# A change to a kernel

A Trainium2 kernel in Tile. Each change is traced through the code before it is run; then its result is given, and at the end why.

## The inputs

From the reference program:

~~~python
kernel_name = 'mk_adj_seq_d4_adj_128_1134f4'
~~~

The reference program's inputs, by name, type and shape:

~~~text
x: float32 [8, 2048, 128]
adj: int32 [2048, 2048]
L0_gnn_Wq: float32 [128, 128]
L0_gnn_Wk: float32 [128, 128]
L0_gnn_Wv: float32 [128, 128]
L0_gnn_Wo: float32 [128, 128]
L0_gnn_bo: float32 [128]
L0_gnn_ln1_g: float32 [128]
L0_gnn_ln1_b: float32 [128]
L0_gnn_W1: float32 [128, 256]
L0_gnn_b1: float32 [256]
L0_gnn_W2: float32 [256, 128]
L0_gnn_b2: float32 [128]
L0_gnn_ln2_g: float32 [128]
L0_gnn_ln2_b: float32 [128]
L1_gnn_Wq: float32 [128, 128]
L1_gnn_Wk: float32 [128, 128]
L1_gnn_Wv: float32 [128, 128]
L1_gnn_Wo: float32 [128, 128]
L1_gnn_bo: float32 [128]
L1_gnn_ln1_g: float32 [128]
L1_gnn_ln1_b: float32 [128]
L1_gnn_W1: float32 [128, 256]
L1_gnn_b1: float32 [256]
L1_gnn_W2: float32 [256, 128]
L1_gnn_b2: float32 [128]
L1_gnn_ln2_g: float32 [128]
L1_gnn_ln2_b: float32 [128]
L2_gnn_W: float32 [128, 128]
L2_gnn_a_src: float32 [128]
L2_gnn_a_dst: float32 [128]
L2_gnn_ln_gamma: float32 [128]
L2_gnn_ln_beta: float32 [128]
L3_gnn_W: float32 [128, 128]
L3_gnn_a_src: float32 [128]
L3_gnn_a_dst: float32 [128]
L3_gnn_ln_gamma: float32 [128]
L3_gnn_ln_beta: float32 [128]
~~~

## The kernel

This version passes the check below. Parts that the changes do not touch are left out, as marked.

~~~python
from contextlib import ExitStack
import concourse.bass as bass
import concourse.tile as tile
from concourse import mybir
from concourse.masks import make_identity
from concourse._compat import with_exitstack
F32 = mybir.dt.float32
F16 = mybir.dt.float16
BF16 = mybir.dt.bfloat16
FP8 = mybir.dt.float8e4
I32 = mybir.dt.int32
AF = mybir.ActivationFunctionType
ALU = mybir.AluOpType
AX = mybir.AxisListType
P = 128
B, N, D = 8, 2048, 128
NT = N // P
NH = 8
HD = 16
FF = 256
NEG = -1e30
CLAMP = 1e29
EPS = 1e-5
SLOPE = 0.2
NB = 8
CHUNK = 4 * NB * (D + 1)
KVB = 6
AHEAD = 3
SCALED = 2
BASE, MANY, FOLD = 28, 16, 2
CAPS = [BASE + FOLD, 23, 21, 20, 19, 18, 18, 17, 16, 16, 15, 14, 14, 13, 12, 11]
SEG = 128
BINS = 64
SUM_MIN, SUM_MAX = 1e-25, 1e30
def split(s, n):
    k = -(-s // n)
    return [s // k + (i < s % k) for i in range(k)]
def pieces(t, n):
    res, k = [], 0
    for m in split(CAPS[t] if t > 0 else BASE, n):
        res.append((k, m, False))
        k += m
    if t == 0:
        res.insert(1, (BASE, FOLD, True))
    return res
@with_exitstack
def sparse_path(ctx: ExitStack, tc: tile.TileContext, ins: dict, out: bass.AP, flag: bass.AP):
    nc = tc.nc
    const = ctx.enter_context(tc.tile_pool(name="const", bufs=1))
    work = ctx.enter_context(tc.tile_pool(name="work", bufs=2))
    small = ctx.enter_context(tc.tile_pool(name="small", bufs=2))
    dram = ctx.enter_context(tc.tile_pool(name="dram", bufs=1, space=bass.MemoryType.DRAM))
    pacc = ctx.enter_context(tc.tile_pool(name="pacc", bufs=2, space=bass.MemoryType.PSUM))
    pw = ctx.enter_context(tc.tile_pool(name="pw", bufs=1, space=bass.MemoryType.PSUM))
    pm = ctx.enter_context(tc.tile_pool(name="pm", bufs=3, space=bass.MemoryType.PSUM))
    def misc():
        return pm.tile([P, 512], F32, tag="m", name="m")
    ident = const.tile([P, P], F32, name="ident")
    make_identity(nc, ident)
    ident_bf = const.tile([P, P], BF16, name="ident_bf")
    nc.vector.tensor_copy(ident_bf, ident)
    ones_bf = const.tile([P, P], BF16, name="ones_bf")
    nc.vector.memset(ones_bf, 1.0)
    center = const.tile([P, P], F32, name="center")
    nc.vector.tensor_scalar_add(center, ident, -1.0 / P)
    onesc = const.tile([P, 1], F32, name="onesc")
    nc.vector.memset(onesc, 1.0)
    half = const.tile([P, 4], F32, name="half")
    nc.vector.memset(half, -0.5)
    spread = const.tile([P, P], F32, name="spread")
# ... lines 71 to 74 left out
    merge = const.tile([P, P], F32, name="merge")
# ... lines 76 to 79 left out
    group = const.tile([P, P // MANY], F32, name="group")
# ... lines 81 to 83 left out
    eps = const.tile([P, 1], F32, name="eps")
    nc.vector.memset(eps, (EPS / D) ** 0.5)
    iota1 = const.tile([P, N], F16, name="iota1")
    nc.gpsimd.iota(iota1, [[1, N]], base=1, channel_multiplier=0, allow_small_or_imprecise_dtypes=True)
    node = const.tile([P, NT], F32, name="node")
    nc.gpsimd.iota(node, [[P, NT]], base=0, channel_multiplier=1, allow_small_or_imprecise_dtypes=True)
    bufs = [const.tile([P, CHUNK], F32, name=f"kv{i}") for i in range(KVB)]
    turn = [-1]
    def buffer():
        turn[0] += 1
        return bufs[turn[0] % KVB]
    kept = [dram.tile([P, B * P], F32, name=f"kept{t}") for t in range(NT)]
    perm = const.tile([P, NT], I32, name="perm")
    lists = const.tile([P, sum(CAPS)], I32, name="lists")
    lmask = const.tile([P, sum(CAPS)], F32, name="lmask")
    lmask_bf = const.tile([P, sum(CAPS)], BF16, name="lmask_bf")
    first = [sum(CAPS[:t]) for t in range(NT)]
    s_own = const.tile([P, NT, B], F32, name="s_own")
    over = const.tile([P, 2, NT], F32, name="over")
    found = dram.tile([N, N // SEG * 8], F32, name="found")
    dmin = const.tile([P, 4, NT], F32, name="dmin")
    dmax = const.tile([P, 4, NT], F32, name="dmax")
    pair = pw.tile([P, 512], F32, name="pair")
    def load(name, shape, src=None):
        t = const.tile(shape, F32, name=f"w_{name}")
        nc.scalar.dma_start(t, ins[name] if src is None else src)
        return t
    spare = [0, work.tile([P, NB * 2 * D], F32, tag="rows", name="spare", bufs=1)]
    def line(n):
        if spare[0] + n > NB * 2 * D:
            spare[:] = [0, work.tile([P, B, D], F32, tag="xn", name="spare1", bufs=1)]
            spare[1] = spare[1].rearrange("p b d -> p (b d)")
        spare[0] += n
        return spare[1][:1, spare[0] - n : spare[0]]
    def row(name, n):
        t = line(n)
        nc.scalar.dma_start(t, ins[name].rearrange("p a b -> p (a b)") if n > D else ins[name])
        return t
    W = {}
# ... lines 123 to 132 left out
    for l in (2, 3):
        W[l] = {
            "h": const.tile([P, D + 2], F32, name=f"w_L{l}_h"),
# ... lines 136 to 140 left out
    last_g = const.tile([P, D], F32, name="last_g")
    last_b = const.tile([P, D], F32, name="last_b")
# ... lines 143 to 146 left out
    def parts(row, k):
        n = row.shape[-1]
        t = const.tile([P, n], BF16, name=f"parts_{k}")
        nc.vector.memset(t, 0.0)
        for i in range(3):
            h = part.bitcast(BF16)[:, :n]
            nc.vector.tensor_copy(h, row)
            nc.vector.tensor_copy(t[32 * i : 32 * i + 1, :], h)
            if i < 2:
                nc.vector.tensor_sub(row, row, h)
        return t
    def fold(w, gain, offset_col, columns):
        pr = pair
        nc.tensor.matmul(pr[:1, :columns], offset_col, w[:, :columns], start=True, stop=True)
        yield
        r = line(columns)
        nc.vector.tensor_copy(r, pr[:1, :columns])
        nc.vector.tensor_scalar_mul(w[:, :columns], w[:, :columns], gain)
        return r
    def centered(w):
        m = small.tile([P, 1], F32, tag="mean", name="mean")
        m = m[: w.shape[0], :]
        nc.vector.tensor_reduce(m, w, axis=AX.X, op=ALU.add)
        nc.vector.tensor_scalar_mul(m, m, -1.0 / D)
        nc.vector.tensor_scalar_add(w, w, m)
    def residual(gain, k):
        t = const.tile([P, P], F32, name=f"res_{k}")
        nc.vector.tensor_scalar_mul(t, center, gain)
        return t
# ... lines 176 to 221 left out
    def width(l):
        return NB * (2 * D if l < 2 else D + 1)
    tables = [dram.tile([N, width(l)], F32, name=f"table{l}") for l in range(4)]
    x_rows = ins["x_nodes"]
    def state_tile():
        return work.tile([P, B, P], F32, tag="xT", name="xT", bufs=3)
    def load_state(t):
        xT = state_tile()
        nc.sync.dma_start(xT.rearrange("p b n -> p (b n)"), kept[t])
        return xT
    def gather(l, at, dst):
        nc.gpsimd.indirect_dma_start(
            out=dst, out_offset=None, in_=tables[l][:, :],
            in_offset=bass.IndirectOffsetOnAxis(ap=lists[:, at : at + 1], axis=0),
            bounds_check=N - 1, oob_is_err=False,
        )
    def transpose4(src):
        pt = misc()
        for j in range(4):
            nc.tensor.transpose(pt[:, j * P : (j + 1) * P], src[:, j, :], ident)
        return pt.rearrange("p (b c) -> p b c", c=P)
    def fetch_state(t, box):
        x = work.tile([P, B, D], F32, tag="xn", name="xs", bufs=1)
        nc.gpsimd.indirect_dma_start(
            out=x.rearrange("p b d -> p (b d)"), out_offset=None, in_=x_rows,
            in_offset=bass.IndirectOffsetOnAxis(ap=perm[:, t : t + 1], axis=0),
        )
        box["x"] = state_tile()
        for _ in range(3):
            yield
        for i in range(0, B, 4):
            pt = transpose4(x[:, i : i + 4, :])
            yield
            nc.scalar.copy(box["x"][:, i : i + 4, :], pt)
        box["ready"] = True
        yield
    def find_lists(t):
        every = work.tile([P, N // SEG * 8], F32, tag="cand", name="cand", bufs=3)
        nc.gpsimd.indirect_dma_start(
            out=every, out_offset=None, in_=found,
            in_offset=bass.IndirectOffsetOnAxis(ap=perm[:, t : t + 1], axis=0),
        )
        for _ in range(12):
            yield
        s = CAPS[t] if t > 0 else BASE + FOLD * (P // MANY)
        rounds = s // 8 + 1
        top = small.tile([P, 48], F32, tag="top", name="top")
        for r in range(rounds):
            nc.vector.max(top[:, 8 * r : 8 * r + 8], every)
            if r + 1 < rounds:
                nc.vector.match_replace(every, top[:, 8 * r : 8 * r + 8], every, 0.0)
            if r % 3 == 2:
                yield
        nc.vector.tensor_copy(over[:, 1, t : t + 1], top[:, s : s + 1])
        if t == 0:
            few = small.tile([P, 1], F32, tag="few", name="few", bufs=1)
            nc.vector.tensor_single_scalar(few, node[:, 0:1], float(MANY), op=ALU.is_ge)
            nc.vector.scalar_tensor_tensor(
                over[:, 1, 0:1], top[:, BASE : BASE + 1], few, over[:, 1, 0:1],
                op0=ALU.mult, op1=ALU.max,
            )
            pf = misc()[:, : s - BASE]
            nc.tensor.matmul(pf, spread, top[:, BASE:s], start=True, stop=True)
            own = small.tile([P, P // MANY, FOLD], F32, tag="own", name="own", bufs=1)
            nc.vector.tensor_mul(
                own, pf.rearrange("p (g i) -> p g i", i=FOLD),
                group[:, :, None].to_broadcast([P, P // MANY, FOLD]),
            )
            s = CAPS[0]
            nc.vector.tensor_reduce(
                top[:, BASE:s], own.rearrange("p g i -> p i g"), axis=AX.X, op=ALU.add
            )
        sl = slice(first[t], first[t] + s)
        nc.vector.tensor_scalar(lmask[:, sl], top[:, :s], 0.0, NEG, op0=ALU.is_equal, op1=ALU.mult)
        nc.vector.tensor_copy(lmask_bf[:, sl], lmask[:, sl])
        far = small.tile([P, 48], F32, tag="far", name="far")
        nc.vector.tensor_scalar(
            far[:, :s], top[:, :s], 0.0, float(2 * N), op0=ALU.is_equal, op1=ALU.mult
        )
        nc.vector.scalar_tensor_tensor(
            lists[:, sl], top[:, :s], -1.0, far[:, :s], op0=ALU.add, op1=ALU.add
        )
        yield
    def reciprocal_sums(l, t, w, columns, folded):
        sums = small.tile([P, columns], F32, tag="sums", name="sums")
        n = CAPS[t] if t > 0 else BASE
        nc.vector.tensor_reduce(
            sums, w[:, :n, :].rearrange("p s c -> p c s"), axis=AX.X, op=ALU.add
        )
        if t == 0:
            ps = misc()[:, :columns]
            for i in range(FOLD):
                nc.tensor.matmul(ps, merge, folded[:, i, :], start=i == 0, stop=i == FOLD - 1)
            nc.vector.tensor_add(sums, sums, ps)
        nc.vector.tensor_reduce(dmin[:, l, t : t + 1], sums, axis=AX.X, op=ALU.min)
        nc.vector.tensor_reduce(dmax[:, l, t : t + 1], sums, axis=AX.X, op=ALU.max)
        nc.vector.reciprocal(sums, sums)
        return sums
    def normed(z, dst):
        yield
        ss = small.tile([P, 4], F32, tag="ss", name="ss", bufs=3)
# ... lines 323 to 327 left out
        rs = small.tile([P, 4], F32, tag="rs", name="rs", bufs=3)
# ... lines 329 to 333 left out
        yield
    def put_rows(l, t, rows):
        nc.gpsimd.indirect_dma_start(
            out=tables[l][:, :],
            out_offset=bass.IndirectOffsetOnAxis(ap=perm[:, t : t + 1], axis=0),
            in_=rows[:, : width(l)], in_offset=None,
        )
    def project(l, i, xT, rows, t):
        w = W[l]
        if l < 2:
            for h in range(0, 4, 2):
                pp = misc().rearrange("p (b c) -> p b c", c=2 * D)
                if w["bias"] is not None:
                    nc.tensor.matmul(
                        pp, ones_bf, w["bias"][:, None, D:].to_broadcast([P, 2, 2 * D]),
                        start=True, stop=False, skip_group_check=True,
                    )
                for j in range(2):
                    nc.tensor.matmul(
                        pp[:, j, :], xT[:, i + h + j, :], w["qkv"][:, D:],
                        start=w["bias"] is None and j == 0, stop=True, skip_group_check=True,
                    )
                yield
                at = (i + h) * 2 * D
                nc.scalar.copy(rows[:, at : at + 512], pp.rearrange("p b c -> p (b c)"))
        else:
            pp = misc().rearrange("p (b c) -> p b c", c=D)
            nc.tensor.matmul(
                pp, ones_bf, w["bias"][:, None, :D].to_broadcast([P, 4, D]),
                start=True, stop=False, skip_group_check=True,
            )
            ps = misc()[:, :8].rearrange("p (b c) -> p b c", c=2)
            for j in range(4):
                nc.tensor.matmul(
                    pp[:, j, :], xT[:, i + j, :], w["h"][:, :D],
                    start=False, stop=True, skip_group_check=True,
                )
            nc.tensor.matmul(
                ps, ones_bf, w["bias"][:, None, D:].to_broadcast([P, 4, 2]),
                start=True, stop=False, skip_group_check=True,
            )
            for j in range(4):
                nc.tensor.matmul(
                    ps[:, j, :], xT[:, i + j, :], w["h"][:, D:], start=False, stop=True,
                    skip_group_check=True,
                )
            yield
            nc.scalar.copy(rows[:, i * D : (i + 4) * D], pp.rearrange("p b c -> p (b c)"))
            nc.scalar.copy(rows[:, NB * D + i : NB * D + i + 4], ps[:, :, 0])
            nc.scalar.copy(s_own[:, t, i : i + 4], ps[:, :, 1])
    def state_done(l, t, box):
        box["halves"] = box.get("halves", 0) + 1
        if box["halves"] == 2:
            nc.sync.dma_start(kept[t], box["x"].rearrange("p b n -> p (b n)"))
            put_rows(l + 1, t, box["rows"])
    def attention_begin(l, t, box):
        wt = W[l]
        while "ready" not in box:
            yield
        xT = box["x"]
        if t == 0:
            qf = work.tile([P, NB, D], F32, tag="q", name="qf")
        box["q"] = q = work.tile([P, NB, D], F32, tag="q", name="q")
        for i in range(0, NB, 4):
            pq = misc().rearrange("p (b c) -> p b c", c=D)
            if wt["bias"] is not None:
                nc.tensor.matmul(
                    pq, ones_bf, wt["bias"][:, None, :D].to_broadcast([P, 4, D]),
                    start=True, stop=False, skip_group_check=True,
                )
            for j in range(4):
                nc.tensor.matmul(
                    pq[:, j, :], xT[:, i + j, :], wt["qkv"][:, :D],
                    start=wt["bias"] is None and j == 0, stop=True, skip_group_check=True,
                )
            yield
            nc.scalar.copy(q[:, i : i + 4, :], pq)
        box["asked"] = True
        yield
        if t == 0:
            box["qf"] = qf
            for i in range(0, NB, 4):
                pq = misc()
                nc.tensor.matmul(
                    pq, spread, q[:, i : i + 4, :].rearrange("p b d -> p (b d)"), start=True, stop=True
                )
                yield
                nc.scalar.copy(qf[:, i : i + 4, :].rearrange("p b d -> p (b d)"), pq)
            yield
    def attention_chunk(l, c):
        box, t, k, ns = c["box"], c["t"], c["k"], c["ns"]
        if k == 0:
            box["acc"] = pacc.tile([P, NB // 4, 512], F32, tag="acc", name="acc")
            box["w"] = work.tile([P, max(CAPS), NB * NH], F32, tag="w", name="w", bufs=1)
# ... lines 428 to 432 left out
        sc = small.tile([P, 2, NB * NH], F32, tag="sc", name="sc", bufs=3)
# ... lines 434 to 442 left out
        yield
        vv = kv[:, :, :, D:].rearrange("p s b (j h) -> p (s b) j h", h=NH)
        nc.vector.tensor_mul(
            vv, vv,
            w[:, k : k + ns, :].rearrange("p s (b h) -> p (s b) h", h=NH)[:, :, None, :]
            .to_broadcast([P, ns * NB, HD, NH]),
        )
        yield
        for i in range(ns):
            for j in range(NB // 4):
                nc.tensor.matmul(
                    acc[:, j, :], merge if c["folded"] else ident, kv[:, i, 4 * j : 4 * j + 4, D:],
                    start=k + i == 0, stop=c["last"] and i == ns - 1,
                )
            yield
    def sums(l, t, box):
        folded = box["w"][:, BASE:, :] if l < 2 else box.get("wf")
        box["r"] = reciprocal_sums(l, t, box["w"], NB * (NH if l < 2 else 1), folded)
    def outputs(l, t, box):
        r, acc = box["r"], box["acc"]
        box["o"] = o = work.tile([P, NB, D], F32, tag="o", name="o", bufs=1)
        if l < 2:
            nc.vector.tensor_mul(
                o.rearrange("p b (j h) -> p b j h", h=NH),
                acc.rearrange("p a (b j h) -> p (a b) j h", j=HD, h=NH),
                r.rearrange("p (b h) -> p b h", h=NH)[:, :, None, :].to_broadcast([P, NB, HD, NH]),
            )
        else:
            nc.vector.tensor_mul(
                o, acc.rearrange("p a (b c) -> p (a b) c", c=D),
                r[:, :, None].to_broadcast([P, NB, D]),
            )
        if l < 3:
            box["rows"] = work.tile([P, NB * 2 * D], F32, tag="rows", name="rows", bufs=1)
    def attention_tail(l, t, box, i):
        wt = W[l]
        xT = box["x"]
        oT = work.tile([P, 4, P], F32, tag="oT", name="oT")
        pt = transpose4(box["o"][:, i : i + 4, :])
        yield
        nc.scalar.copy(oT, pt)
        yield
        z = misc().rearrange("p (b c) -> p b c", c=D)
# ... lines 486 to 497 left out
        n1 = work.tile([P, 4, D], F32, tag="n", name="n1")
        yield from normed(z, n1)
        n1T = work.tile([P, 4, P], F32, tag="nT", name="n1T")
# ... lines 501 to 504 left out
        hT = work.tile([P, 2, 4, P], F32, tag="hT", name="hT", bufs=1)
# ... lines 506 to 532 left out
        n2 = work.tile([P, 4, D], F32, tag="n", name="n2")
        yield from normed(y, n2)
        pt = transpose4(n2)
        yield
        nc.scalar.copy(xT[:, i : i + 4, :], pt)
        yield
        yield from project(l + 1, i, xT, box["rows"], t)
        yield
        state_done(l, t, box)
    def gat_chunk(l, c):
        box, t, k, ns = c["box"], c["t"], c["k"], c["ns"]
        if k == 0:
            box["acc"] = pacc.tile([P, NB // 4, 512], F32, tag="acc", name="acc")
            at, n = (0 if t % 2 == 0 else 512 - NB * CAPS[t]), CAPS[t]
            box["w"] = pair[:, at : at + NB * n].rearrange("p (s b) -> p s b", b=NB)
        acc, w = box["acc"], box["w"]
        hs = c["buf"]
        e = misc()[:, : ns * NB].rearrange("p (s b) -> p s b", b=NB)
        at = first[t] + k
        nc.tensor.matmul(
            e, ident_bf, lmask_bf[:, at : at + ns, None].to_broadcast([P, ns, NB]),
            start=True, stop=False,
        )
        nc.tensor.matmul(
            e, spread if c["folded"] else ident, s_own[:, t, None, :].to_broadcast([P, ns, NB]),
            start=False, stop=False,
        )
        nc.tensor.matmul(e, ident, hs[:, :, NB * D :], start=False, stop=True)
        wc = w[:, k : k + ns, :]
        wa = small.tile([P, 4, NB], F32, tag="wa", name="wa")
        wb = small.tile([P, 4, NB], F32, tag="wb", name="wb")
        nc.scalar.activation(wa[:, :ns, :], e, AF.Exp)
        nc.scalar.activation(wb[:, :ns, :], e, AF.Exp, scale=SLOPE)
        yield
        nc.vector.tensor_max(wc, wa[:, :ns, :], wb[:, :ns, :])
        if c["folded"]:
            box["wf"] = small.tile([P, FOLD, NB], F32, tag="wf", name="wf", bufs=1)
            nc.vector.tensor_max(box["wf"], wa[:, :ns, :], wb[:, :ns, :])
        ws = small.tile([P, 4, SCALED], F32, tag="ws", name="ws")
        nc.vector.tensor_max(
            ws[:, :ns, :], wa[:, :ns, NB - SCALED :], wb[:, :ns, NB - SCALED :]
        )
        yield
        hv = hs[:, :, : NB * D].rearrange("p s (b c) -> p s b c", b=NB)
        nv = NB - SCALED
        nc.vector.tensor_mul(
            hv[:, :, :nv, :], hv[:, :, :nv, :], wc[:, :, :nv, None].to_broadcast([P, ns, nv, D])
        )
        for i in range(ns):
            for b in range(nv, NB):
                nc.scalar.mul(hv[:, i, b, :], hv[:, i, b, :], ws[:, i, b - nv : b - nv + 1])
        yield
        left = -(-ns // 2)
        if ns > 1:
            nc.vector.tensor_add(hv[:, : ns - left], hv[:, : ns - left], hv[:, left:ns])
        yield
        for i in range(left):
            for j in range(NB // 4):
                nc.tensor.matmul(
                    acc[:, j, :], merge if c["folded"] else ident, hv[:, i, 4 * j : 4 * j + 4, :],
                    start=k + i == 0, stop=c["last"] and i == left - 1,
                )
        yield
    def gat_tail(l, t, box, i):
        wt = W[l]
        xT = box["x"]
# ... lines 599 to 611 left out
        n2 = work.tile([P, 4, D], F32, tag="n", name="n2")
        yield from normed(y, n2)
        if l == 2:
            pt = transpose4(n2)
            yield
            nc.scalar.copy(xT[:, i : i + 4, :], pt)
            yield
            yield from project(3, i, xT, box["rows"], t)
            yield
            state_done(l, t, box)
        else:
            for _ in range(4):
                yield
# ... lines 625 to 627 left out
            nc.gpsimd.indirect_dma_start(
                out=out[i // 4],
                out_offset=bass.IndirectOffsetOnAxis(ap=perm[:, t : t + 1], axis=0),
                in_=n2.rearrange("p b d -> p (b d)"), in_offset=None,
            )
    def start():
        adj = [bufs[3 + i // 2][:, i % 2 * N : (i % 2 + 1) * N].bitcast(I32) for i in range(6)]
        xs = [bufs[0][:, i * B * D : (i + 1) * B * D] for i in range(4)]
        xTs = [bufs[1][:, i * B * D : (i + 1) * B * D] for i in range(4)]
# ... lines 637 to 639 left out
        falling = small.tile([P, BINS], F16, tag="falling", name="falling", bufs=1)
# ... lines 641 to 644 left out
        earlier = small.tile([P, P], BF16, tag="earlier", name="earlier", bufs=1)
# ... lines 646 to 648 left out
        steps = small.tile([P, NT + 1], F32, tag="steps", name="steps", bufs=1)
# ... lines 650 to 652 left out
        def load_adj(t):
            if t < NT:
                nc.sync.dma_start(adj[t % 6], ins["adj"][t * P : (t + 1) * P, :])
        def load_x(t):
            if t < NT:
                nc.sync.dma_start(xs[t % 4], x_rows[t * P : (t + 1) * P, :])
        def turned(t):
            return xTs[t % 4].rearrange("p (b n) -> p b n", n=P)
        def turn_x(t):
            if t >= NT:
                return
            xn = xs[t % 4].rearrange("p (b d) -> p b d", d=D)
            for i in range(0, B, 4):
                nc.scalar.copy(turned(t)[:, i : i + 4, :], transpose4(xn[:, i : i + 4, :]))
            load_x(t + 4)
        def first_rows(t):
            xT = turned(t)
            for i in range(0, B, 4):
                for _ in project(0, i, xT, tops[t % 2], t):
                    pass
            nc.scalar.dma_start(tables[0][t * P : (t + 1) * P, :], tops[t % 2])
        none = small.tile([P, NT], F32, tag="none", name="none", bufs=1)
        left = small.tile([P, NT], F32, tag="left", name="left", bufs=1)
        same = small.tile([P, NT, BINS], BF16, tag="same", name="same", bufs=1)
        more = small.tile([P, NT, BINS], BF16, tag="more", name="more", bufs=1)
        places = pacc.tile([P, NT, BINS], F32, tag="acc", name="places")
        hb = NT // 2
        def add(lhsT, rhs, a, b):
            for i in range(0, NT, hb):
                lo, hi = max(a, i), min(b, i + hb)
                if lo < hi:
                    nc.tensor.matmul(
                        places[:, lo:hi, :], lhsT, rhs[:, None, :].to_broadcast([P, hi - lo, BINS]),
                        start=False, stop=False, skip_group_check=True,
                    )
        nil = small.tile([P, 1], F32, tag="nil", name="nil", bufs=1)
        nc.vector.memset(nil, 0.0)
        zero = small.tile([P, BINS], BF16, tag="zero", name="zero", bufs=1)
# ... lines 691 to 696 left out
        def zeros(src, dst):
            junk = work.tile([P, src.shape[-1]], BF16, tag="o", name="junk", bufs=1)
            nc.scalar.activation(junk, src, AF.Relu, bias=onesc, scale=-1.0, accum_out=dst)
        def neighbours(t):
            val = work.tile([P, N], F16, tag="val", name="val")
# ... lines 702 to 706 left out
            cand = work.tile([P, N // SEG, 8], F32, tag="cand", name="cand", bufs=3)
# ... lines 708 to 712 left out
        def count(t):
            d = small.tile([P, 1], F32, tag="d", name="d")
            nc.vector.tensor_scalar_max(d, none[:, t : t + 1], float(N - BINS + 1))
            nc.vector.tensor_scalar(same[:, t], falling, d, None, op0=ALU.is_equal)
            nc.vector.tensor_scalar(more[:, t], falling, d, None, op0=ALU.is_gt)
            add(ones_bf, more[:, t], 0, NT)
            add(earlier, same[:, t], t, t + 1)
            add(ones_bf, same[:, t], t + 1, NT)
# ... lines 721 to 741 left out
        rank = small.tile([P, NT], F32, tag="rank", name="rank", bufs=1)
        nc.vector.tensor_reduce(rank, picked, axis=AX.X, op=ALU.add)
# ... lines 744 to 748 left out
        lo1 = small.tile([P, NT], F32, tag="lo1", name="lo1", bufs=1)
# ... lines 750 to 754 left out
        both = small.tile([P, NT, 2, NT], BF16, tag="both", name="both", bufs=1)
# ... lines 756 to 760 left out
        for t in range(NT):
            low = small.tile([P, P], BF16, tag="low", name="low", bufs=3)
# ... lines 763 to 767 left out
        part1 = small.tile([P, NT], F32, tag="part1", name="part1", bufs=1)
        nc.vector.tensor_copy(part1, pn[:, :NT])
        nc.vector.tensor_add(perm, part1, pn[:, NT : 2 * NT])
        nc.vector.scalar_tensor_tensor(
            over[:, 0, :], left, float(N - N // SEG * 8), none, op0=ALU.add, op1=ALU.subtract
        )
        for i in (3, 4, 5):
            nc.scalar.copy(bufs[i], nil.to_broadcast([P, CHUNK]))
    threads = []
    tails = []
    pace = [1.0, 0.0]
    def advance(group):
        for g in list(group):
            if next(g, 0) == 0:
                group.remove(g)
    def slot():
        advance(threads)
        pace[1] += pace[0]
        while pace[1] >= 1:
            pace[1] -= 1
            advance(tails)
    def drain():
        while threads or tails:
            advance(threads)
            advance(tails)
    def tail(l, t, box, chunks_left):
        while tails:
            advance(tails)
        stages = (28, 28, 18, 20)[l]
        pace[:] = [max(1.0, stages / (3 * max(chunks_left, 1))), 0.0]
        def rest():
            for _ in range(2 if l < 2 else 3):
                yield
            outputs(l, t, box)
            part = attention_tail if l < 2 else gat_tail
            tails.append(part(l, t, box, 0))
            tails.append(later(3, lambda: part(l, t, box, 4)))
            yield
        tails.append(rest())
    def later(n, make):
        for _ in range(n):
            yield
        yield from make()
    def layer(l):
        boxes = [{} for _ in range(NT)]
        att = l < 2
        per = 2 if att else 4
        chunks = []
# ... lines 816 to 820 left out
        def fetch(c):
            if c >= n:
                return
            c = chunks[c]
            c["buf"] = buffer()[:, : c["ns"] * width(l)].rearrange("p (s c) -> p s c", s=c["ns"])
            for i in range(c["ns"]):
                gather(l, first[c["t"]] + c["k"] + i, c["buf"][:, i])
        def state(t):
            if t < NT:
                if l == 0:
                    threads.append(fetch_state(t, boxes[t]))
                else:
                    boxes[t].update(x=load_state(t), ready=True)
        def begin(t):
            if att:
                threads.append(attention_begin(l, t, boxes[t]))
        if l == 0:
            threads.append(find_lists(0))
            state(0)
            drain()
        for i in range(AHEAD):
# ... lines 842 to 850 left out
        def go(i, times=1):
            if 0 <= i < n:
                for _ in range(times):
                    next(run[i], None)
        def is_last(i):
            return 0 <= i < n and chunks[i]["last"]
        def end(i):
            t = chunks[i]["t"]
            left = len(pieces(t + 1, per)) if t + 1 < NT else 1
            tail(l, t, chunks[i]["box"], left)
            state(t + 2)
        if not att:
            go(0)
        for i in range(n + 2):
            fetch(i + AHEAD)
            if i < n and chunks[i]["k"] == 0:
                t = chunks[i]["t"]
                if l == 0 and t + 2 < NT:
                    threads.append(find_lists(t + 2))
                if t == 0:
                    state(1)
                while att and "asked" not in chunks[i]["box"]:
                    advance(threads)
            if i + 2 < n and chunks[i + 2]["k"] == 0:
                begin(chunks[i + 2]["t"])
            if att:
                go(i - 2)
# ... lines 878 to 899 left out
        drain()
# ... lines 901 to 904 left out
    ok = small.tile([P, 4], F32, tag="ok", name="ok", bufs=1)
    nc.vector.tensor_reduce(ok[:, 0:1], dmin.rearrange("p a b -> p (a b)"), axis=AX.X, op=ALU.min)
    nc.vector.tensor_reduce(ok[:, 1:2], dmax.rearrange("p a b -> p (a b)"), axis=AX.X, op=ALU.max)
    nc.vector.tensor_reduce(ok[:, 2:3], over.rearrange("p a b -> p (a b)"), axis=AX.X, op=ALU.max)
    nc.vector.tensor_single_scalar(ok[:, 0:1], ok[:, 0:1], SUM_MIN, op=ALU.is_ge)
    nc.vector.tensor_single_scalar(ok[:, 1:2], ok[:, 1:2], SUM_MAX, op=ALU.is_le)
    nc.vector.tensor_single_scalar(ok[:, 2:3], ok[:, 2:3], 0.0, op=ALU.is_le)
    nc.vector.tensor_mul(ok[:, 0:1], ok[:, 0:1], ok[:, 1:2])
    nc.vector.tensor_mul(ok[:, 0:1], ok[:, 0:1], ok[:, 2:3])
    pk = misc()
    nc.tensor.matmul(pk[:1, :1], ok[:, 0:1], onesc, start=True, stop=True)
    bad = small.tile([1, 1], I32, tag="bad", name="bad", bufs=1)
    nc.vector.tensor_scalar(bad, pk[:1, :1], -1.0, float(P), op0=ALU.mult, op1=ALU.add)
    nc.sync.dma_start(flag, bad)
@with_exitstack
def general_path(ctx: ExitStack, tc: tile.TileContext, ins: dict, outs: list):
    nc = tc.nc
    x_in, adj = ins["x"], ins["adj"]
    B, N, D = x_in.shape
    NT = N // P
    CH = 512
    NCH = N // CH
    TPC = CH // P
    const = ctx.enter_context(tc.tile_pool(name="const", bufs=1))
    work = ctx.enter_context(tc.tile_pool(name="work", bufs=1))
    small = ctx.enter_context(tc.tile_pool(name="small", bufs=2))
    ps = ctx.enter_context(tc.tile_pool(name="ps", bufs=3, space=bass.MemoryType.PSUM))
    po = ctx.enter_context(tc.tile_pool(name="po", bufs=2, space=bass.MemoryType.PSUM))
    def big_psum():
        return ps.tile([P, 2, CH], F32, tag="s", name="s")
    ident = const.tile([P, P], F32, name="ident")
    make_identity(nc, ident)
    ident_bf = const.tile([P, P], BF16, name="ident_bf")
    nc.vector.tensor_copy(ident_bf, ident)
    ident_neg = const.tile([P, P], BF16, name="ident_neg")
    nc.vector.tensor_scalar_mul(ident_neg, ident, NEG)
    sel = const.tile([P, 4, 32], F32, name="sel")
# ... lines 942 to 945 left out
    one_col = const.tile([P, 1], F32, name="one_col")
# ... lines 947 to 949 left out
    one_row = const.tile([P, 256], F32, name="one_row")
    nc.vector.memset(one_row, 0.0)
    nc.vector.memset(one_row.rearrange("p (h r) -> p h r", r=32)[:, :, HD : HD + 1], 1.0)
    ones1 = const.tile([1, P], F32, name="ones1")
    nc.vector.memset(ones1, 1.0)
    half = const.tile([P, NT], F32, name="half")
    nc.vector.memset(half, -0.5)
    def load_x(b):
        xt = work.tile([P, NT, D], F32, tag="x", name=f"x{b}", bufs=2)
        nc.sync.dma_start(xt, x_in[b].rearrange("(t p) d -> p t d", p=P))
        return xt
    x_next = load_x(0)
    def bcast(name):
        t = const.tile([P, D], F32, name=name)
        src = ins[name]
        nc.gpsimd.dma_start(
            t, bass.AP(tensor=src.tensor, offset=src.offset, ap=[[0, P], [1, D]])
        )
        return t
    def attn_weights(l):
        w = {}
        for k in ("Wq", "Wk", "Wv"):
            t = const.tile([P, 256], F32, name=f"L{l}_{k}")
# ... lines 973 to 978 left out
        wo = const.tile([P, 2, D], F32, name=f"L{l}_Wo")
# ... lines 980 to 987 left out
        FF = ins[f"L{l}_gnn_W1"].shape[1]
        w["W1"] = const.tile([P, FF], F32, name=f"L{l}_W1")
        nc.gpsimd.dma_start(w["W1"], ins[f"L{l}_gnn_W1"])
        w["W2"] = const.tile([P, FF // P, D], F32, name=f"L{l}_W2")
# ... lines 992 to 994 left out
        w["b1"] = const.tile([P, FF // P], F32, name=f"L{l}_b1")
# ... lines 996 to 999 left out
        w["b2"] = const.tile([1, D], F32, name=f"L{l}_b2")
# ... lines 1001 to 1004 left out
    def gat_weights(l):
        w = {"W": const.tile([P, D], F32, name=f"L{l}_W")}
        nc.gpsimd.dma_start(w["W"], ins[f"L{l}_gnn_W"])
        w["a"] = const.tile([P, 2], F32, name=f"L{l}_a")
        for i, k in enumerate(("a_src", "a_dst")):
            nc.gpsimd.dma_start(w["a"][:, i : i + 1], ins[f"L{l}_gnn_{k}"][:, None])
        for k in ("ln_gamma", "ln_beta"):
            w[k] = bcast(f"L{l}_gnn_{k}")
        return w
    W = {0: attn_weights(0), 1: attn_weights(1), 2: gat_weights(2), 3: gat_weights(3)}
    mask_n = const.tile([P, NT, N], FP8, name="mask_n")
    mask_t = const.tile([P, NT, N], FP8, name="mask_t")
    for t in range(NT):
        a = work.tile([P, 2, 1024], I32, tag="qt" if t % 2 else "kt", name="adj_i")
        nc.sync.dma_start(a, adj[t * P : (t + 1) * P, :].rearrange("p (a b) -> p a b", a=2))
        m = work.tile([P, N], BF16, tag="p", name="mask_bf", bufs=6)
# ... lines 1021 to 1024 left out
        pt = ps.tile([P, NT, P], BF16, tag="s", name="mask_tp")
# ... lines 1026 to 1030 left out
    def layer_norm(xc, k, g, b):
        st = small.tile([P, k, 6], F32, tag="st", name="st")
        mv = small.tile([P, k, 2], F32, tag="mv", name="mv")
# ... lines 1034 to 1036 left out
        rs = small.tile([P, k], F32, tag="rs", name="rs")
# ... lines 1038 to 1046 left out
    def transposed(x):
        xT = work.tile([P, N], F32, tag="xT", name="xT")
        for q in range(2):
            pt = big_psum().rearrange("p a b -> p (a b)")
            for i in range(8):
                nc.tensor.transpose(pt[:, i * P : (i + 1) * P], x[:, 8 * q + i, :], ident)
            nc.any.tensor_copy(xT[:, q * 1024 : (q + 1) * 1024], pt)
        return xT
    def attention(x, w):
        xT = transposed(x)
        qT = work.tile([P, 2, N], F32, tag="qt", name="qT")
        kT = work.tile([P, 2, N], F32, tag="kt", name="kT")
        v = work.tile([P, NT, 256], F32, tag="v", name="v")
# ... lines 1060 to 1099 left out
        pm = work.tile([P, NT, NH, NCH], F32, tag="pm", name="pm")
# ... lines 1101 to 1109 left out
        nm = small.tile([P, NT, NH], F32, tag="nm", name="nm", bufs=1)
        nc.vector.tensor_reduce(nm, pm, axis=AX.X, op=ALU.max, negate=True)
        for g in range(2):
            aug = work.tile([P, NT, 4, 32], F32, tag="xT", name="aug")
# ... lines 1114 to 1126 left out
        def tail(c, oT):
            rec = work.tile([P, 2, CH], F32, tag="rec", name="rec")
            pb = big_psum()
            for g in range(2):
                nc.tensor.matmul(
                    pb[:, g, :], sel.rearrange("p a b -> p (a b)"), oT[:, g, :],
                    start=True, stop=True,
                )
            nc.vector.reciprocal(rec, pb)
            nc.vector.tensor_mul(oT, oT, rec)
            yield
            xc = x[:, c * TPC : (c + 1) * TPC, :]
            pz = po.tile([P, TPC, D], F32, tag="o", name="pz")
            for i in range(TPC):
                for g in range(2):
                    nc.tensor.matmul(
                        pz[:, i, :], oT[:, g, i * P : (i + 1) * P], w["Wo"][:, g, :],
                        start=g == 0, stop=g == 1,
                    )
            nc.vector.tensor_add(xc, xc, pz)
            layer_norm(xc, TPC, w["ln1_g"], w["ln1_b"])
            yield
            pt = po.tile([P, CH], F32, tag="o", name="pt")
            for i in range(TPC):
                nc.tensor.transpose(pt[:, i * P : (i + 1) * P], xc[:, i, :], ident)
            x1T = work.tile([P, CH], F32, tag="x1T", name="x1T")
            nc.vector.tensor_copy(x1T, pt)
            yield
            ph = big_psum()
            hT = work.tile([P, 2, CH], F32, tag="hT", name="hT")
            for f in range(2):
                nc.tensor.matmul(
                    ph[:, f, :], w["W1"][:, f * P : (f + 1) * P], x1T, start=True, stop=True
                )
                nc.vector.tensor_scalar(
                    hT[:, f, :], ph[:, f, :], w["b1"][:, f : f + 1], 0.0,
                    op0=ALU.add, op1=ALU.max,
                )
            yield
            py = po.tile([P, TPC, D], F32, tag="o", name="py")
            for i in range(TPC):
                for f in range(2):
                    nc.tensor.matmul(
                        py[:, i, :], hT[:, f, i * P : (i + 1) * P], w["W2"][:, f, :],
                        start=f == 0, stop=False,
                    )
                nc.tensor.matmul(py[:, i, :], ones1, w["b2"], start=False, stop=True)
            nc.vector.tensor_add(xc, xc, py)
            layer_norm(xc, TPC, w["ln2_g"], w["ln2_b"])
        def times_v(acc, g, mt, pr):
            for j in range(4):
                nc.tensor.matmul(
                    acc[32 * j : 32 * j + 32, :],
                    v[:, mt, g * P + 32 * j : g * P + 32 * j + 32], pr[j // 2][:, j % 2, :],
                    start=mt == 0, stop=mt == NT - 1, tile_position=(0, 32 * j),
                )
        ending = None
        late = None
        for c in range(NCH):
            oT = work.tile([P, 2, CH], F32, tag="oT", name="oT", bufs=2)
            for g in range(2):
                acc = po.tile([P, CH], F32, tag="o", name="acc")
                for mt in range(NT):
                    tiles = scores(kT, qT, mt * P, c * CH, g, mask_t[:, mt, c * CH : (c + 1) * CH])
                    pr = []
                    for i in range(2):
                        e = work.tile([P, 2, CH], F32, tag="p", name="e", bufs=6)
# ... lines 1194 to 1209 left out
    def gat(x, w):
        xT = transposed(x)
        pair = work.tile([P, 2, N], F32, tag="qt", name="hT_row")
        rows = work.tile([P, 2, N], F32, tag="kt", name="rows")
        h = work.tile([P, NT, D + 1], F32, tag="v", name="h")
# ... lines 1215 to 1232 left out
        s = small.tile([P, 2, NT], F32, tag="s_col", name="s_col")
        pp = po.tile([P, NT, 2], F32, tag="o", name="ps_col")
# ... lines 1235 to 1239 left out
        def as_row(dst, col):
            for q in range(2):
                pr = big_psum().rearrange("p a b -> p (a b)")
                for i in range(8):
                    t = 8 * q + i
                    nc.tensor.transpose(
                        pr[:, i * P : (i + 1) * P], col[:, t : t + 1].to_broadcast([P, P]), ident
                    )
                nc.any.tensor_copy(dst[:, q * 1024 : (q + 1) * 1024], pr)
        as_row(row_s, s[:, 1, :])
        mj = small.tile([P, NT, 2], F32, tag="mj", name="mj", bufs=1)
        for t in range(NT):
            for q in range(2):
                sl = slice(q * 1024, (q + 1) * 1024)
                z = work.tile([P, 1024], F32, tag="p", name="z", bufs=6)
# ... lines 1255 to 1258 left out
        m = small.tile([P, NT], F32, tag="m", name="m", bufs=1)
        nc.vector.tensor_reduce(m, mj, axis=AX.X, op=ALU.max)
        nc.vector.tensor_scalar_max(m, m, -CLAMP)
        nc.vector.tensor_add(m, m, s[:, 0, :])
        lm = small.tile([P, NT], F32, tag="lm", name="lm", bufs=1)
        nc.vector.scalar_tensor_tensor(lm, m, SLOPE, m, op0=ALU.mult, op1=ALU.max)
        ca = small.tile([P, NT], F32, tag="ca", name="ca", bufs=1)
        nc.vector.tensor_sub(ca, s[:, 0, :], lm)
        cb = small.tile([P, NT], F32, tag="cb", name="cb", bufs=1)
# ... lines 1268 to 1272 left out
        s02 = small.tile([P, NT], F32, tag="s02", name="s02")
        nc.vector.tensor_scalar_mul(s02, s[:, 1, :], SLOPE)
        HW = 1024
        for q in range(N // HW):
            sl = slice(q * HW, (q + 1) * HW)
            acc = [big_psum().rearrange("p a (b c) -> p a b c", b=2) for _ in range(2)]
            for mt in range(NT):
                e = work.tile([P, HW], F32, tag="p", name="eb", bufs=6)
# ... lines 1281 to 1296 left out
            for k in range(2):
                a = acc[k].rearrange("p a b c -> p (a b) c")
                r = small.tile([P, 4], F32, tag="r", name="r")
# ... lines 1300 to 1318 left out
_ATTN = ("Wq", "Wk", "Wv", "Wo", "bo", "ln1_g", "ln1_b", "W1", "b1", "W2", "b2", "ln2_g", "ln2_b")
_GAT = ("W", "a_src", "a_dst", "ln_gamma", "ln_beta")
_INS = (
# ... lines 1322 to 1331 left out
        def heads_last(m):
            return m.reshape(D, NH, HD).transpose(0, 2, 1).reshape(D, D)
# ... lines 1334 to 1346 left out
def kernel(**inputs):
# ... lines 1348 to 1353 left out
    for name, a in laid.items():
        arrays[f"in_{name}_dram"] = a
        aps[name] = nc.dram_tensor(
            f"in_{name}_dram", a.shape, mybir.dt.from_np(a.dtype), kind="ExternalInput"
        ).ap()
    outs = [
        nc.dram_tensor(f"out_{i}_dram", [N, 4 * D], F32, kind="ExternalOutput").ap()
        for i in range(B // 4)
    ]
    with tile.TileContext(nc) as tc:
        with tc.tile_pool(name="flag", bufs=1, space=bass.MemoryType.DRAM) as fp:
            flag = fp.tile([1, 1], I32, name="flag")
# ... lines 1366 to 1372 left out
    return np.ascontiguousarray(np.concatenate(halves, axis=0))
~~~

## The check

Each version is built for the chip and then run in the instruction-level simulator with its race detector on. The run must end, and the outputs must be finite and agree with the reference within bounds. A version can fail by a data race, a semaphore race, a deadlock, NaN or inf, wrong values, a read of memory that it has not written, or a refusal by the build. The simulator fills memory that was never written with NaN and refuses most reads of bytes that still belong to an earlier tile. Tile gives a tile its slot at its first write; tiles of one tag take their slots in the order in which the code first writes them, while other ready work may be reordered; a deadlock over slots is found when the kernel is built.

## Change 1, to the kernel above

~~~diff
--- before.py
+++ after.py
@@ -302,6 +302,13 @@
             lists[:, sl], top[:, :s], -1.0, far[:, :s], op0=ALU.add, op1=ALU.add
         )
         yield
+    def folded_sums(w, box):
+        columns = w.shape[-1]
+        ps = misc()[:, :columns]
+        for i in range(FOLD):
+            nc.tensor.matmul(ps, merge, w[:, i, :], start=i == 0, stop=i == FOLD - 1)
+        box["folded"] = small.tile([P, columns], F32, tag="folded", name="folded", bufs=1)
+        nc.scalar.copy(box["folded"], ps)
     def reciprocal_sums(l, t, w, columns, folded):
         sums = small.tile([P, columns], F32, tag="sums", name="sums")
         n = CAPS[t] if t > 0 else BASE
@@ -309,10 +316,7 @@
             sums, w[:, :n, :].rearrange("p s c -> p c s"), axis=AX.X, op=ALU.add
         )
         if t == 0:
-            ps = misc()[:, :columns]
-            for i in range(FOLD):
-                nc.tensor.matmul(ps, merge, folded[:, i, :], start=i == 0, stop=i == FOLD - 1)
-            nc.vector.tensor_add(sums, sums, ps)
+            nc.vector.tensor_add(sums, sums, folded)
         nc.vector.tensor_reduce(dmin[:, l, t : t + 1], sums, axis=AX.X, op=ALU.min)
         nc.vector.tensor_reduce(dmax[:, l, t : t + 1], sums, axis=AX.X, op=ALU.max)
         nc.vector.reciprocal(sums, sums)
@@ -448,6 +452,8 @@
             .to_broadcast([P, ns * NB, HD, NH]),
         )
         yield
+        if c["folded"]:
+            folded_sums(w[:, BASE:, :], box)
         for i in range(ns):
             for j in range(NB // 4):
                 nc.tensor.matmul(
@@ -456,8 +462,7 @@
                 )
             yield
     def sums(l, t, box):
-        folded = box["w"][:, BASE:, :] if l < 2 else box.get("wf")
-        box["r"] = reciprocal_sums(l, t, box["w"], NB * (NH if l < 2 else 1), folded)
+        box["r"] = reciprocal_sums(l, t, box["w"], NB * (NH if l < 2 else 1), box.get("folded"))
     def outputs(l, t, box):
         r, acc = box["r"], box["acc"]
         box["o"] = o = work.tile([P, NB, D], F32, tag="o", name="o", bufs=1)
@@ -472,8 +477,10 @@
                 o, acc.rearrange("p a (b c) -> p (a b) c", c=D),
                 r[:, :, None].to_broadcast([P, NB, D]),
             )
-        if l < 3:
+    def rows_of(box):
+        if "rows" not in box:
             box["rows"] = work.tile([P, NB * 2 * D], F32, tag="rows", name="rows", bufs=1)
+        return box["rows"]
     def attention_tail(l, t, box, i):
         wt = W[l]
         xT = box["x"]
@@ -536,7 +543,7 @@
         yield
         nc.scalar.copy(xT[:, i : i + 4, :], pt)
         yield
-        yield from project(l + 1, i, xT, box["rows"], t)
+        yield from project(l + 1, i, xT, rows_of(box), t)
         yield
         state_done(l, t, box)
     def gat_chunk(l, c):
@@ -559,8 +566,8 @@
         )
         nc.tensor.matmul(e, ident, hs[:, :, NB * D :], start=False, stop=True)
         wc = w[:, k : k + ns, :]
-        wa = small.tile([P, 4, NB], F32, tag="wa", name="wa")
-        wb = small.tile([P, 4, NB], F32, tag="wb", name="wb")
+        wa = small.tile([P, 4, NB], F32, tag="wa", name="wa", bufs=3)
+        wb = small.tile([P, 4, NB], F32, tag="wb", name="wb", bufs=3)
         nc.scalar.activation(wa[:, :ns, :], e, AF.Exp)
         nc.scalar.activation(wb[:, :ns, :], e, AF.Exp, scale=SLOPE)
         yield
@@ -568,7 +575,7 @@
         if c["folded"]:
             box["wf"] = small.tile([P, FOLD, NB], F32, tag="wf", name="wf", bufs=1)
             nc.vector.tensor_max(box["wf"], wa[:, :ns, :], wb[:, :ns, :])
-        ws = small.tile([P, 4, SCALED], F32, tag="ws", name="ws")
+        ws = small.tile([P, 4, SCALED], F32, tag="ws", name="ws", bufs=3)
         nc.vector.tensor_max(
             ws[:, :ns, :], wa[:, :ns, NB - SCALED :], wb[:, :ns, NB - SCALED :]
         )
@@ -586,6 +593,8 @@
         if ns > 1:
             nc.vector.tensor_add(hv[:, : ns - left], hv[:, : ns - left], hv[:, left:ns])
         yield
+        if c["folded"]:
+            folded_sums(box["wf"], box)
         for i in range(left):
             for j in range(NB // 4):
                 nc.tensor.matmul(
@@ -616,7 +625,7 @@
             yield
             nc.scalar.copy(xT[:, i : i + 4, :], pt)
             yield
-            yield from project(3, i, xT, box["rows"], t)
+            yield from project(3, i, xT, rows_of(box), t)
             yield
             state_done(l, t, box)
         else:
@@ -773,28 +782,35 @@
         )
         for i in (3, 4, 5):
             nc.scalar.copy(bufs[i], nil.to_broadcast([P, CHUNK]))
+    def verdict():
+        ok = small.tile([P, 4], F32, tag="ok", name="ok", bufs=1)
+        nc.vector.tensor_reduce(ok[:, 0:1], dmin.rearrange("p a b -> p (a b)"), axis=AX.X, op=ALU.min)
+        nc.vector.tensor_reduce(ok[:, 1:2], dmax.rearrange("p a b -> p (a b)"), axis=AX.X, op=ALU.max)
+        nc.vector.tensor_reduce(ok[:, 2:3], over.rearrange("p a b -> p (a b)"), axis=AX.X, op=ALU.max)
+        nc.vector.tensor_single_scalar(ok[:, 0:1], ok[:, 0:1], SUM_MIN, op=ALU.is_ge)
+        nc.vector.tensor_single_scalar(ok[:, 1:2], ok[:, 1:2], SUM_MAX, op=ALU.is_le)
+        nc.vector.tensor_single_scalar(ok[:, 2:3], ok[:, 2:3], 0.0, op=ALU.is_le)
+        nc.vector.tensor_mul(ok[:, 0:1], ok[:, 0:1], ok[:, 1:2])
+        nc.vector.tensor_mul(ok[:, 0:1], ok[:, 0:1], ok[:, 2:3])
+        pk = misc()
+        nc.tensor.matmul(pk[:1, :1], ok[:, 0:1], onesc, start=True, stop=True)
+        bad = small.tile([1, 1], I32, tag="bad", name="bad", bufs=1)
+        nc.vector.tensor_scalar(bad, pk[:1, :1], -1.0, float(P), op0=ALU.mult, op1=ALU.add)
+        nc.sync.dma_start(flag, bad)
     threads = []
     tails = []
-    pace = [1.0, 0.0]
     def advance(group):
         for g in list(group):
             if next(g, 0) == 0:
                 group.remove(g)
     def slot():
         advance(threads)
-        pace[1] += pace[0]
-        while pace[1] >= 1:
-            pace[1] -= 1
-            advance(tails)
+        advance(tails)
     def drain():
         while threads or tails:
             advance(threads)
             advance(tails)
-    def tail(l, t, box, chunks_left):
-        while tails:
-            advance(tails)
-        stages = (28, 28, 18, 20)[l]
-        pace[:] = [max(1.0, stages / (3 * max(chunks_left, 1))), 0.0]
+    def tail(l, t, box):
         def rest():
             for _ in range(2 if l < 2 else 3):
                 yield
@@ -856,8 +872,7 @@
             return 0 <= i < n and chunks[i]["last"]
         def end(i):
             t = chunks[i]["t"]
-            left = len(pieces(t + 1, per)) if t + 1 < NT else 1
-            tail(l, t, chunks[i]["box"], left)
+            tail(l, t, chunks[i]["box"])
             state(t + 2)
         if not att:
             go(0)
@@ -897,25 +912,13 @@
                 if is_last(i - 2):
                     end(i - 2)
                 slot()
+        if l == 3:
+            verdict()
         drain()
     with tc.manual_schedule():
         start()
         for l in range(4):
             layer(l)
-    ok = small.tile([P, 4], F32, tag="ok", name="ok", bufs=1)
-    nc.vector.tensor_reduce(ok[:, 0:1], dmin.rearrange("p a b -> p (a b)"), axis=AX.X, op=ALU.min)
-    nc.vector.tensor_reduce(ok[:, 1:2], dmax.rearrange("p a b -> p (a b)"), axis=AX.X, op=ALU.max)
-    nc.vector.tensor_reduce(ok[:, 2:3], over.rearrange("p a b -> p (a b)"), axis=AX.X, op=ALU.max)
-    nc.vector.tensor_single_scalar(ok[:, 0:1], ok[:, 0:1], SUM_MIN, op=ALU.is_ge)
-    nc.vector.tensor_single_scalar(ok[:, 1:2], ok[:, 1:2], SUM_MAX, op=ALU.is_le)
-    nc.vector.tensor_single_scalar(ok[:, 2:3], ok[:, 2:3], 0.0, op=ALU.is_le)
-    nc.vector.tensor_mul(ok[:, 0:1], ok[:, 0:1], ok[:, 1:2])
-    nc.vector.tensor_mul(ok[:, 0:1], ok[:, 0:1], ok[:, 2:3])
-    pk = misc()
-    nc.tensor.matmul(pk[:1, :1], ok[:, 0:1], onesc, start=True, stop=True)
-    bad = small.tile([1, 1], I32, tag="bad", name="bad", bufs=1)
-    nc.vector.tensor_scalar(bad, pk[:1, :1], -1.0, float(P), op0=ALU.mult, op1=ALU.add)
-    nc.sync.dma_start(flag, bad)
 @with_exitstack
 def general_path(ctx: ExitStack, tc: tile.TileContext, ins: dict, outs: list):
     nc = tc.nc
~~~

### Trace

1. The hunks in order.
   - `folded_sums` is new: a `misc()` PSUM tile (tag "m", 3 slots), `FOLD` matmuls, and a ScalarE copy into `small` tag "folded", bufs=1.
   - `reciprocal_sums` adds the SBUF tile `folded` in place of its own PSUM product.
   - `attention_chunk` and `gat_chunk` call `folded_sums` in the folded chunk; `sums` passes `box.get("folded")`.
   - `outputs` no longer makes `rows`; `rows_of(box)` makes it at `project`.
   - Tags wa, wb and ws go from 2 to 3 slots.
   - The verdict lines move into `verdict()`, called before layer 3's `drain()`.
   - `pace` goes; `slot()` advances the tails exactly once.
   - `tail` loses `while tails: advance(tails)` and its argument; `end` is adapted.

2. `folded_sums`: are the bytes written first? In layers 0 and 1 `w[:, BASE:, :]` is slots 28 and 29 of `w`. `pieces(0, n)` inserts `(28, 2, True)` at position 1, so the folded chunk covers exactly them. The printed multiply in that chunk reads `w[:, k : k + ns, :]` with k=28, ns=2, so w is already in use there. Columns are 64, and the output is [128, 64] fp32, 256 bytes in one bank. In layers 2 and 3 `box["wf"]` is written by `tensor_max` two yields earlier, with 8 columns. Start on i=0 and stop on i=1 form a closed group in a fresh bank. ScalarE may read PSUM. These operands are legal.

3. Does `folded` exist when read? `reciprocal_sums` reads it only for t == 0, and the folded chunk is second of tile 0, ahead of the last chunk. The shape [P, 64] or [P, 8] matches `sums`. One slot is reused once per layer, after the previous layer's `sums(…, 0, …)`. Closed.

4. wa, wb, ws growth: 128 + 128 + 32 bytes per partition, plus 256 for "folded". This is small; the total cannot be formed, because many allocations are left out.

5. `verdict()` before `drain()`: it reads `dmin`, `dmax`, `over`. Their writers are `reciprocal_sums`, `find_lists` and `start`. `rest()` calls `outputs` and appends the two halves, and never calls `sums`; no tail writes them. The call of `sums` is in left-out lines of `layer`; `outputs` needs `box["r"]`. If the loop calls it beside the last chunk, all are written before the verdict. `misc()` there is an ordinary rotation. No fault is shown.

6. `rows` lazily, bufs=1: with overlapping tails, is tile t's rows read after tile t+1 first writes its own? `state_done` of t reads it at the second half's end, and t+1's first half reaches `project` about a whole chunk run later. Both halves of one tile share one box entry. The order appears preserved. `o` likewise is read at the first stage of each half, early in the tail. These two tags suit overlap.

7. The removed loop `while tails: advance(tails)` guaranteed that tile t-1's tail had been completely issued before tile t's tail and, after it in `end`, before `state(t + 2)`. What rests on that guarantee? `state_tile()` has tag "xT", bufs=3. Tile t's x is used by its tail through `nc.scalar.copy(xT[:, i : i + 4, :], pt)`, `project`, and finally `nc.sync.dma_start(kept[t], box["x"]…)` in `state_done`. At `end(t)`, x[t] is needed, x[t+1] was made at `end(t-1)`, and `state(t + 2)` makes a third. The slot it takes is x[t-1]'s. So x[t-1] must be finished by then.

8. Is it finished without the loop? Tail t-1 now gets one advance per slot. The removed code gives the figures: `stages = (28, 28, 18, 20)[l]` against `3 * chunks_left` slots. Layer 1, per=2:
   - t=1: CAPS 23, 12 chunks, 36 slots, above 28. Done in time.
   - t=7: CAPS 17, 9 chunks, 27 slots, borderline.
   - t=8: CAPS 16, 8 chunks, 24 slots. Four stages remain.
   - t=13: CAPS 13, 7 chunks, 21 slots. Seven stages remain, and `state(15)` still runs.
   Earlier the pace was 28/24 or 28/21 there, and the loop finished any remainder.

9. The figure 28 is an estimate, so layer 2 is counted from printed yields alone. `rest()` yields 3 times, and the 4th advance runs `outputs` and appends both halves. `advance` iterates a copy, so half 0 starts at the 5th. `later(3, …)` yields at 5, 6, 7 and starts half 4 at the 8th. `gat_tail` for l == 2 has at least two yields in `normed`, one after `transpose4`, one after the copy, one in `project`, and one before `state_done`: six. So `state_done` is reached no earlier than advance 14, and left-out yields only raise that. Layer 2 has per=4: t=11, 12 and 13 have CAPS 14, 14, 13, giving 4 chunks and about 12 slots. 12 is below 14. At `end(11)`, tail 10 is therefore not finished. The number of `slot()` calls per chunk is in left-out lines; the factor 3 comes from the removed pace formula.

10. What happens then, with t=11 in layer 2 (or earlier with five chunks, 15 slots against 18)? `state(13)` calls `load_state(13)`, whose first write is `nc.sync.dma_start(xT…, kept[13])`. The three slots hold x[10], x[11], x[12]. The load must wait for x[10]'s release, which depends on all its accessors. The last of these is `nc.sync.dma_start(kept[10], …)`, issued later in the code and on the same queue, inside `tc.manual_schedule()`. The load is ahead of the store in the sync queue, and waits on it. Could reordering save it? The schedule is stated to be manual, so the order follows the code. That closes a cycle over slots.

11. Could layer 0 fail first? `fetch_state` writes box["x"] with a ScalarE copy some five thread advances after `end(t)`. With 7 chunks (t=11 to 13), 21 + 5 = 26 is below 28, so a ScalarE copy into x[t+2] may stand ahead of tail t-1's last ScalarE copies. Whether the consequence is the same in kind is not traced here.

12. Weighing: the folded sums, the lazy rows and the verdict hold on the printed lines. The lost drain leaves four live state tiles for three slots where chunk runs are short. A cycle over slots is found while building, before any value is compared. The remaining doubt is the left-out slot count per chunk. The forecast is a deadlock over tag "xT".

Verdict before the run: it deadlocks (chance of passing: 17 in 100).

### Result

The version deadlocked.

~~~text
DeadlockException: Deadlock detected!
Tile xT_10632 (needed by I-10633, InstDMACopy from kernel.py::230) is waiting for a slot of tag 'xT' (without tag= or offset=, a tile's tag is its name) of pool 'work' (bufs=3); all of that tag's slots are held by xT_10300, xT_9596, xT_9951.
If the tiles on a line above must be live at the same time, raise bufs= for their tag or give some of them another tag.
  line 1366, in kernel: with tile.TileContext(nc) as tc:
~~~

## Trying a fix

Steps 7 to 10 found this fault. `xT_10632`, first written by the DMA `I-10633` at line 230 (likely `load_state`), finds the 3 slots of tag "xT" in pool `work` held by `xT_9596`, `xT_9951` and `xT_10300`. Restoring the drain in `tail` frees the oldest before `state(t + 2)`.

~~~diff
--- before.py
+++ after.py
@@ -812,4 +812,6 @@
             advance(tails)
     def tail(l, t, box):
+        while tails:
+            advance(tails)
         def rest():
             for _ in range(2 if l < 2 else 3):
~~~

With the loop back, the last use of x[t-1] is issued before `state(t + 2)`, so three slots suffice and no space is added. `project` can hold two of three `misc()` slots over a yield, which overlapping tails could also exhaust. The folded sums, lazy rows, unit pace and early verdict stay. The risk left is a second fault in these, above all the place of the last `sums` before `verdict()`, which is in lines left out, or a new `misc()` order without `pace`. Chance of passing: 85 in 100.

The patched version passed the check.

The pass confirms that with the loop back x[t-1]'s last accesses precede the request for x[t+2]; the patched version was not run on a chip. It cures the fault but adds more order than needed: the loop also runs at `end(14)` and `end(15)`, where `state` requests nothing. It gives up overlap between tails. The doubt about `sums` rested on left-out lines; no hunk was tested alone.

## Why change 1 failed

A tile gets its slot at its first write, and a reused slot is free only after the last access of the tile that held it; that is how the framework works. The trace reads `tc.manual_schedule()` as keeping the order of the code. Under that reading, which the deadlock fits, where that access and the new first write are on the same queue, as the store and the load of step 10 are, that access must come in the code before the new first write. Before the change, the deleted loop in `tail` ensured this for `state(t + 2)`. By the numbers of the left-out lines, line 230 is the DMA in `load_state`, so the layer is 1, 2 or 3. Which of these it is, and which tiles t are meant, the message does not state.

On a chip. The build stops while the instructions are being ordered, so no program exists and nothing reaches a chip.

The trace in hindsight. Steps 7 to 10 decided it, and the runs bear them out. One step is false: step 2 says `wf` is written "two yields earlier"; `gat_chunk` has three yields between that `tensor_max` and `folded_sums`, which does not affect the finding. Recounting confirms 14 advances against 12. CAPS 16, 16 and 15 give t=8, 9 and 10 the same four chunks, so on this count the shortfall in layer 2 begins before t=11. The slot count per chunk stood on left-out lines of `layer` and the removed pace formula; the result supports it without measuring it. Step 11's layer 0 variant is not what the message reports, and the restored loop covers it too. Step 6 left `rows` and `o` at "appears preserved"; the patched version keeps both the lazy `rows_of` and one slot each, and passed, but with the loop back successive tails no longer overlap, so the pass does not test them under overlap.

To carry over. When a change removes a loop that finishes earlier generators before new tiles are requested, count the live tiles of each rotating tag at the next first write. Compare the advances the old work still needs with those the shortest tile supplies.
